# A change to a kernel

A Trainium2 kernel in Tile for eight cores. Each change is traced through the code before it is run; then its result is given, and at the end why.

## The inputs

From the reference program:

~~~python
kernel_name = 'mk_metaformer_d2_conv_nchw1024_r4_6d2b71'
~~~

The reference program's inputs, by name, type and shape, before any split over the cores:

~~~text
x: bfloat16 [16, 256, 16, 16]
L0_conv_conv_w: bfloat16 [8, 8]
L0_conv_conv_b: bfloat16 [8]
L0_conv_gn_w: bfloat16 [8]
L0_conv_gn_b: bfloat16 [8]
L0_ffn_gate_w: bfloat16 [8, 256]
L0_ffn_w1: bfloat16 [8, 512, 256]
L0_ffn_w2: bfloat16 [8, 256, 512]
L0_ffn_w3: bfloat16 [8, 512, 256]
L1_conv_weight: bfloat16 [256, 256]
L1_conv_bias: bfloat16 [256, 1]
L1_ffn_gate_w: bfloat16 [256, 8]
L1_ffn_gate_b: bfloat16 [8]
L1_ffn_w1: bfloat16 [8, 256, 1024]
L1_ffn_b1: bfloat16 [8, 1024]
L1_ffn_w2: bfloat16 [8, 1024, 256]
L1_ffn_b2: bfloat16 [8, 256]
~~~

## The kernel

This version passes the check below. Parts that the changes do not touch are left out, as marked.

~~~python
import heapq
from concourse import mybir
import concourse.bass as bass
from concourse.dve_ops import TENSOR_MUL_SAT
from concourse.kernels.custom_comms.mesh import tile_mesh_allgather_device
BF = mybir.dt.bfloat16
F32 = mybir.dt.float32
F16 = mybir.dt.float16
U32 = mybir.dt.uint32
I32 = mybir.dt.int32
AF = mybir.ActivationFunctionType
OP = mybir.AluOpType
AX = mybir.AxisListType
ET = mybir.EngineType
E = 8
BIG = 3.0e38
HOP = 0.16
SLACK = 0.15
LAG = 0.3
def input_shard_spec():
    return {"x": (("core_a", "core_b", "hbm"), None, None, None)}
def kernel(tc, ins, outs):
    nc = tc.nc
    PS = bass.MemoryType.PSUM
    with (
        tc.tile_pool(name="const", bufs=1) as cp,
        tc.tile_pool(name="work", bufs=1) as wp,
        tc.tile_pool(name="small0", bufs=1) as s0,
        tc.tile_pool(name="small1", bufs=1) as s1,
        tc.tile_pool(name="psum", bufs=1, space=PS) as pp,
    ):
        Kernel(tc, nc, ins, outs[0], cp, wp, (s0, s1), pp).run()
class Kernel:
    def __init__(self, tc, nc, ins, out, cp, wp, sps, pp):
        self.tc, self.nc, self.ins, self.out = tc, nc, ins, out
        self.cp, self.wp, self.sps, self.pp = cp, wp, sps, pp
        self.yrn = 0
        self.done = {}
        self.sides = set()
    def image(self, b):
        self.b, self.sp = b, self.sps[b]
    BANK = {"h": 0, "h1": 2048, "g": 4096, "g1": 6144, "y": 8192, "xg": 10240, "m0": 12288, "m1": 14336}
    def bank(self, shape, dt, name, tag=None):
        tag = tag or name
        return self.pp.tile(shape, dt, name=name, tag=name + tag, offset=self.BANK[tag])
    def ps(self, shape, dt=F32):
        return self.bank(shape, dt, f"m{self.b}")
    def w(self, shape, dt, name, tag=None, bufs=1):
        return self.wp.tile(shape, dt, name=f"{name}{self.b}", tag=f"{tag or name}{self.b}", bufs=bufs)
    def weave(self, streams):
# ... lines 51 to 56 left out
        while heap:
# ... lines 58 to 66 left out
            except StopIteration:
                done[g] = t
                continue
            if y[0] == "spawn":
                n += 1
                bb = y[3] if len(y) > 3 else b
                heapq.heappush(heap, (t + y[2] + LAG * bb, n, bb, y[1], t + y[2]))
            elif y[0] == "mark":
                done[y[1]] = t
            elif y[0] == "join":
                waiting[g] = y[1:]
            else:
                start = max(t, free.get(y[0], 0.0))
                free[y[0]] = start + y[1]
                t = start + y[1] + (SLACK if g in self.sides else HOP) if len(y) == 2 else t + y[2]
            heapq.heappush(heap, (t + LAG * b, i, b, g, t))
    def loads(self):
# ... lines 84 to 92 left out
        self.sm = cp.tile([8, 11], BF, name="sm")
        self.gnb_row = cp.tile([128, 8], BF, name="gnb_row")
        self.gate0_n = cp.tile([8, 256], BF, name="gate0_n")
        self.gate1_b = cp.tile([128, 2, 8], BF, name="gate1_b")
        self.gb_row = cp.tile([1, 8], BF, name="gb_row")
        self.cb_row = cp.tile([1, 256], BF, name="cb_row")
        self.b1_n = cp.tile([128, 1024], BF, name="b1_n")
        self.b2_n = cp.tile([8, 256], BF, name="b2_n")
# ... lines 101 to 111 left out
        self.w1t = cp.tile([128, 2, E, 512], BF, name="w1t", tag="w1t")
        self.w3t = cp.tile([128, 2, E, 512], BF, name="w3t")
        self.w2t = cp.tile([128, 4, E, 256], BF, name="w2t")
        self.cwt = cp.tile([128, 2, 256], BF, name="cwt")
        self.u1 = cp.tile([128, E, 2, 1024], BF, name="u1")
        self.u2 = cp.tile([128, E, 8, 256], BF, name="u2")
# ... lines 118 to 130 left out
    def constants(self):
        nc, cp = self.nc, self.cp
        g, v = nc.gpsimd, nc.vector
        one_f = self.one_f = cp.tile([128, 128], F32, name="one_f")
        v.memset(one_f[:], 1.0)
        idf = self.idf = cp.tile([128, 128], F32, name="idf")
        g.affine_select(out=idf[:], in_=one_f[:], pattern=[[-1, 128]], compare_op=OP.is_equal, fill=0.0, base=0, channel_multiplier=1)
        bdf = self.bdf = cp.tile([128, 16, 8], F32, name="bdf")
# ... lines 139 to 141 left out
        self.negh = cp.tile([128, 4], F32, name="negh")
        v.memset(self.negh[:], -0.5)
        self.onebb = cp.tile([128, 128], BF, name="onebb")
        v.memset(self.onebb[:], 1.0)
        self.yr = []
        for i in range(2):
            t = cp.tile([128, 2, 512], BF, name=f"yr{i}")
            v.memset(t[:], 0.0)
            self.yr.append(t)
        self.pool_s = cp.tile([128, 2, 32], F32, name="pool_s")
        v.memset(self.pool_s[:], 0.0)
    def constants_dve(self):
        nc, cp, v, idf = self.nc, self.cp, self.nc.vector, self.idf
        idb = self.idb = cp.tile([128, 128], BF, name="idb")
        v.tensor_copy(idb[:], idf[:])
        for t in range(2):
            v.reduce_sum(self.pool_s[:, t, t * 8:t * 8 + 8], idf[:].rearrange("p (q w) -> p q w", w=16), axis=AX.X)
            v.reduce_sum(self.pool_s[:, t, 16:32], idf[:].rearrange("p (q w) -> p w q", w=16), axis=AX.X)
        v.tensor_scalar_mul(self.pool_s[:], self.pool_s[:], 1.0 / 16.0)
        self.rep = cp.tile([8, 16, 8], BF, name="rep")
        v.tensor_copy(self.rep[:], idb[0:8, 0:8].unsqueeze(1).to_broadcast([8, 16, 8]))
    def constants_conv(self):
# ... lines 164 to 167 left out
        prm = self.prm = cp.tile([128, 11], F32, name="prm")
        v.tensor_copy(prm[:], rp_ps[:, 0:11])
        self.wbd = cp.tile([128, 16, 8], F32, name="wbd")
        v.tensor_mul(self.wbd[:], self.bdf[:], prm[:, 0:8].unsqueeze(1).to_broadcast([128, 16, 8]))
        self.hb = cp.tile([128, 1], F32, name="hb")
        v.tensor_scalar_mul(self.hb[:], prm[:, 8:9], 0.5)
        self.sgn = cp.tile([128, 2], F32, name="sgn")
# ... lines 175 to 177 left out
    def constants_softmax(self):
        nc, cp, prm = self.nc, self.cp, self.prm
        v = nc.vector
        x12 = cp.tile([128, 5], F32, name="x12")
        e9 = cp.tile([128, 9], F32, name="e9")
        d9 = cp.tile([128, 9], F32, name="d9")
# ... lines 184 to 188 left out
        yield
        v.tensor_scalar(out=d9[:], in0=e9[:], scalar1=-1.0, scalar2=1.0, op0=OP.mult, op1=OP.add)
        yield
        v.reciprocal(d9[:], d9[:])
        yield
        v.scalar_tensor_tensor(out=e9[:], in0=e9[:], scalar=1.0, in1=d9[:], op0=OP.add, op1=OP.mult)
        yield
        v.reduce_sum(x12[:, 1:2], e9[:, 0:8], axis=AX.X)
# ... lines 197 to 204 left out
    def constants_pool(self):
        nc, cp = self.nc, self.cp
        g = nc.gpsimd
        self.iota8 = cp.tile([128, 8], F32, name="iota8")
        g.iota(self.iota8[:], pattern=[[1, 8]], base=0, channel_multiplier=0, allow_small_or_imprecise_dtypes=True)
        self.iota1 = cp.tile([128, 512], F16, name="iota1")
        g.iota(self.iota1[:], pattern=[[1, 512]], base=1, channel_multiplier=0, allow_small_or_imprecise_dtypes=True)
        self.upper = cp.tile([128, 128], BF, name="upper")
        g.affine_select(out=self.upper[:], in_=self.onebb[:], pattern=[[1, 128]], compare_op=OP.is_ge, fill=0.0, base=0, channel_multiplier=-1)
    def constants_gate(self):
        nc, cp = self.nc, self.cp
        v = nc.vector
        gc = self.gc = cp.tile([128, 2, 2, 8], F32, name="gc")
# ... lines 218 to 227 left out
        for k in range(2):
            v.scalar_tensor_tensor(out=gc[:, :, k], in0=sg[:, 0:16].rearrange("p (l e) -> p l e", l=2), scalar=-1.0 / 256.0, in1=gc[:, :, k], op0=OP.mult, op1=OP.add)
        self.gateb = cp.tile([128, 8], F32, name="gateb")
        v.tensor_copy(self.gateb[:], sg[:, 16:24])
        yield
    def constants_mid(self):
        nc, cp = self.nc, self.cp
        cw = self.bank([128, 512], F32, "side", "xg")
        for k in range(2):
            nc.tensor.matmul(cw[:, 0:256], lhsT=self.onebb[:], rhs=self.cwt[:, k], start=(k == 0), stop=(k == 1))
        nc.tensor.matmul(cw[:, 256:512], lhsT=self.onebb[0:1, :], rhs=self.cb_row[:], start=True, stop=True)
        for k in range(2):
            nc.vector.scalar_tensor_tensor(out=self.cwt[:, k], in0=cw[:, 0:256], scalar=-1.0 / 256.0, in1=self.cwt[:, k], op0=OP.mult, op1=OP.add)
        self.cb_bc = cp.tile([128, 256], BF, name="cb_bc")
        nc.scalar.copy(self.cb_bc[:], cw[:, 256:512])
        yield "P", 0.4
        yield "V", 0.7
        yield "A", 0.3
        bp = self.bank([128, 10, 8], BF, "side", "xg")
        for f in range(10):
            nc.tensor.transpose(bp[:, f], (self.b1_n[0:8, f * 128:(f + 1) * 128] if f < 8 else self.b2_n[:, (f - 8) * 128:(f - 7) * 128]), self.idb[0:8, 0:8])
        self.bT = cp.tile([128, 10, 8], F32, name="bT")
        nc.scalar.copy(self.bT[:], bp[:])
        yield "P", 0.3
        yield "A", 0.2
    def exp_nonpos(self, dst, src, shape, tag, bias=0.0):
        nc = self.nc
        t = self.sp.tile(shape, F32, name=tag)
        nc.scalar.activation(t[:], src, AF.Tanh, scale=0.5, bias=bias)
        d = self.sp.tile(shape, F32, name=tag + "d")
        nc.vector.tensor_scalar(out=d[:], in0=t[:], scalar1=-1.0, scalar2=1.0, op0=OP.mult, op1=OP.add)
        nc.vector.reciprocal(d[:], d[:])
        nc.vector.scalar_tensor_tensor(out=dst, in0=t[:], scalar=1.0, in1=d[:], op0=OP.add, op1=OP.mult)
    def stats(self, mv, src, n):
        st = self.sp.tile([128, 4, 6], F32, name="st")
        for t in range(n):
            self.nc.vector.bn_stats(st[:, t], src[:, t])
        for t in range(n):
            self.nc.vector.bn_aggr(mv[:, t, 0:2], st[:, t])
    def rstd_dve(self, mv, nm, eps):
        v = self.nc.vector
        v.tensor_scalar_add(mv[:, :, 1], mv[:, :, 1], eps)
        v.tensor_scalar_mul(nm, mv[:, :, 0], -1.0)
    def rstd_pool(self, mv, nm):
        g = self.nc.gpsimd
        g.tensor_tensor(out=mv[:, :, 1], in0=mv[:, :, 1], in1=self.negh[:, 0:2], op=OP.pow)
        g.tensor_mul(mv[:, :, 2], nm, mv[:, :, 1])
    def norm_act(self, dst, src, mv):
        self.nc.scalar.activation(dst, src, AF.Identity, bias=mv[:, 2:3], scale=mv[:, 1:2])
    def norm_dve(self, dst, src, mv):
        self.nc.vector.tensor_scalar(out=dst, in0=src, scalar1=mv[:, 1:2], scalar2=mv[:, 2:3], op0=OP.mult, op1=OP.add)
    def transposes(self, tp, src, ident, ks=(0, 1)):
        for k in ks:
            for t in range(2):
                self.nc.tensor.transpose(tp[:, k, t * 128:(t + 1) * 128], src[:, t, k * 128:(k + 1) * 128], ident[:])
    def conv0(self):
# ... lines 284 to 286 left out
        mv0, nm = sp.tile([128, 4, 3], F32, name="mv0"), sp.tile([128, 4], F32, name="nm0")
        mvb = [mv0[:, 2 * b:2 * b + 2] for b in range(2)]
        nmb = [nm[:, 2 * b:2 * b + 2] for b in range(2)]
        xnk = [self.wp.tile([128, 2, 256], F32, name=f"xnk{b}", tag=f"tmp{b}") for b in range(2)]
# ... lines 291 to 301 left out
        xn = cp.tile([128, 4, 256], F32, name="xn")
        pl = self.wp.tile([128, 2, 4, 2, 16], F32, name="pl")
        sg = self.wp.tile([128, 2, 4, 2, 16], F32, name="sg")
# ... lines 305 to 311 left out
        def means(b):
            for k in range(2):
                for t in range(2):
                    o = (2 * b + k) * 32
                    T.matmul(pp[:, o:o + 32], lhsT=xnk[b][:, t, k * 128:(k + 1) * 128], rhs=self.pool_s[:, t], start=(t == 0), stop=(t == 1))
        def gates(r):
            cps = self.bank([128, 512], F32, f"m{r}")
            T.matmul(cps[:, 0:128], lhsT=self.wbd[:].rearrange("p g o -> p (g o)"), rhs=pl[:, r].rearrange("p q c d -> p (q c d)"), start=True, stop=True)
            a.activation(sg[:, r].rearrange("p q c d -> p (q c d)"), cps[:, 0:128], AF.Tanh, bias=self.hb[:], scale=0.5)
# ... lines 321 to 328 left out
        gts = [[self.wp.tile([128, 4, 256], F32, name=f"gt{b}", tag=f"pe{b}")] for b in range(2)]
        u0, u1 = gts[0][0], gts[1][0]
        def rows(w, q):
            return w[:, q, 0].unsqueeze(3).to_broadcast([128, q.stop - q.start, 16, 16])
        def cols(w, q):
            return w[:, q, 1].unsqueeze(2).to_broadcast([128, q.stop - q.start, 16, 16])
        def px(x, q):
            return x[:, q].rearrange("p q (h w) -> p q h w", h=16)
        halves = [slice(0, 2), slice(2, 4)]
        v.tensor_scalar_add(sg[:, 1, :, 0], sg[:, 1, :, 0], 1.0)
        v.tensor_scalar(out=sg[:, 1, :, 1], in0=sg[:, 1, :, 1], scalar1=1.0, scalar2=self.sgn[:, 0:1], op0=OP.add, op1=OP.mult)
        sm = self.constants_softmax()
        for q in halves:
# ... lines 342 to 352 left out
        mvg = sp.tile([128, 2, 4, 2], F32, name="mvg")
        A, Bc, rs = (sp.tile([128, 2, 4], F32, name=n) for n in ("A", "Bc", "rs"))
        st = sp.tile([128, 4, 6], F32, name="st")
# ... lines 356 to 363 left out
        ym = sp.tile([128, 4], F32, name="ym")
# ... lines 365 to 368 left out
        junk = self.wp.tile([128, 256], F32, name="junk", tag="xhT0")
# ... lines 370 to 372 left out
        ms = sp.tile([128, 4], F32, name="ms")
        g.tensor_mul(ms[:], mvg[:, 0, :, 0], mvg[:, 0, :, 0])
        g.tensor_sub(rs[:, 0], mvg[:, 0, :, 1], ms[:])
        g.tensor_scalar(out=rs[:, 0], in0=rs[:, 0], scalar1=0.0, scalar2=16e-5, op0=OP.max, op1=OP.add)
        g.tensor_tensor(out=rs[:, 0], in0=rs[:, 0], in1=self.negh[:], op=OP.pow)
        v.tensor_scalar_mul(A[:, 1], rs[:, 1], self.sgn[:, 1:2])
        cf = sp.tile([128, 2, 4], F32, name="cf")
# ... lines 380 to 384 left out
        bw = [self.wp.tile([128, 4, 128], F32, name=f"bw{r}", tag=f"bw{r}") for r in range(2)]
        wps = [self.bank([128, 4, 256], F32, "hg"[b]) for b in range(2)]
        def weigh(r, q):
            a.activation(bw[r][:, q], self.bdm, AF.Identity, scale=cf[:, r, q:q + 1])
            T.matmul(wps[q // 2][:, 2 * (q % 2)], lhsT=bw[r][:, q], rhs=(u0, u1)[r][:, q], start=(r == 1), stop=(r == 0))
        weigh(1, 0)
        yr, yb = sp.tile([4, 16], F32, name="yrm"), sp.tile([4, 16, 8], F32, name="yb")
# ... lines 392 to 395 left out
        s6 = sp.tile([128, 12], F32, name="s6")
        yd = sp.tile([128, 4], F32, name="yd")
        v.tensor_mul(Bc[:, 1], mvg[:, 1, :, 0], cf[:, 1])
        v.tensor_sub(yd[:], ym[:], yp[:, 128:132])
        v.tensor_scalar(out=s6[:, 8:12], in0=Bc[:, 1], scalar1=-1.0, scalar2=self.gx, op0=OP.mult, op1=OP.add)
        v.tensor_scalar(out=A[:, 0], in0=rs[:, 0], scalar1=self.prm[:, 9:10], scalar2=None, op0=OP.mult)
        self.exp_nonpos(s6[:, 0:4], yd[:], [128, 4], "e2")
        weigh(1, 2)
        v.tensor_mul(Bc[:, 0], mvg[:, 0, :, 0], A[:, 0])
        v.tensor_mul(cf[:, 0], A[:, 0], s6[:, 0:4])
        v.tensor_scalar(out=Bc[:, 0], in0=Bc[:, 0], scalar1=-1.0, scalar2=self.prm[:, 10:11], op0=OP.mult, op1=OP.add)
        v.tensor_mul(s6[:, 4:8], Bc[:, 0], s6[:, 0:4])
        T.matmul(yp[:, 132:144], lhsT=self.bdm, rhs=s6[:], start=True, stop=True)
        weigh(1, 3)
        yi, hc = sp.tile([128, 4], F32, name="yi"), sp.tile([128, 4], F32, name="hc")
        v.reciprocal(yi[:], yp[:, 132:136])
        v.tensor_mul(cf[:, 0], cf[:, 0], yi[:])
        v.tensor_mul(hc[:], yp[:, 136:140], yi[:])
        v.tensor_add(hc[:], hc[:], yp[:, 140:144])
        v.tensor_scalar_mul(hc[:], hc[:], 0.5)
        th = [self.wp.tile([128, 2, 256], F32, name=f"th{b}", tag=f"tmp{b}") for b in range(2)]
        x1T = [self.wp.tile([128, 2, 256], F32, name=f"x1T{b}") for b in range(2)]
        x1p = [self.bank([128, 2, 256], F32, f"m{b}") for b in range(2)]
        for q in range(4):
            weigh(0, q)
        for q in range(4):
            b, k = q // 2, q % 2
            a.activation(th[b][:, k], wps[b][:, 2 * k], AF.Tanh, bias=hc[:, q:q + 1], scale=0.5)
            v.scalar_tensor_tensor(out=th[b][:, k], in0=th[b][:, k], scalar=1.0, in1=xn[:, q], op0=OP.add, op1=OP.mult)
            v.scalar_tensor_tensor(out=x1T[b][:, k], in0=th[b][:, k], scalar=0.5, in1=self.xin[b][:, 1, k], op0=OP.mult, op1=OP.add)
            for t in range(2):
                T.transpose(x1p[b][:, t, k * 128:(k + 1) * 128], x1T[b][:, k, t * 128:(t + 1) * 128], self.idf[:])
            self.warm(1, "xg")
        return x1p, x1T
    def warm(self, n, tag):
        junk = self.bank([128, 512], F32, "warm", tag)
        for _ in range(n):
            self.nc.tensor.matmul(junk[:], lhsT=self.idb[:], rhs=self.w1t[:, 0, 0], start=True, stop=True)
    def front(self):
        nc = self.nc
        x1p, x1T = self.conv0()
        mv = self.sp.tile([128, 4, 3], F32, name="mvf")
        nm = self.sp.tile([128, 4], F32, name="nm0")
        xh = [self.wp.tile([128, 2, 256], BF, name=f"xh{b}") for b in range(2)]
        lp = self.bank([128, 512], F32, "xg")
        for b in range(2):
            self.logits(0, b, x1T[b], lp)
        self.warm(5, "h")
        for b in range(2):
            m = mv[:, 2 * b:2 * b + 2]
            n = nm[:, 2 * b:2 * b + 2]
            self.stats(m, x1p[b], 2)
            self.rstd_dve(m, n, 1e-5)
            self.rstd_pool(m, n)
        r = self.choose(0, lp, mv, 2)
        for t in range(2):
            self.norm_act(xh[0][:, t], x1p[0][:, t], mv[:, t])
        self.warm(2, "h")
        for b in range(2):
            r["pe"].append(self.wp.tile([128, 2, E, 256], BF, name=f"pe{b}"))
            r["pwT"].append(self.wp.tile([128, 4, 256], BF, name=f"pwT{b}"))
        self.positions(r)
        for b in range(2):
            self.build(r, b, 2, None)
        for t in range(2):
            self.norm_act(xh[1][:, t], x1p[1][:, t], mv[:, 2 + t])
        self.x1b = [self.wp.tile([128, 2, 256], BF, name=f"x1b{b}") for b in range(2)]
        self.x1l = [self.wp.tile([128, 2, 256], BF, name=f"x1l{b}", tag=("pl", "sg")[b]) for b in range(2)]
        for b in range(2):
            nc.gpsimd.tensor_copy(self.x1b[b][:], x1T[b][:])
            nc.gpsimd.tensor_sub(self.x1l[b][:], x1T[b][:], self.x1b[b][:])
        self.warm(6, "h")
        return xh, r
    def joint_stream(self, xh, r):
        yield from self.load(0, 0, r["ci"][0:1], {b: r["co"][0:1, b] for b in range(2)}, r)
        side = self.side0(r)
        self.sides.add(side)
        yield "spawn", side, 1.0
        yield from self.ffn0(xh, r, side)
    def side0(self, r):
        gens = [self.constants_mid()]
        self.sides.add(gens[0])
        yield "spawn", gens[0], 6.0
        yield from self.chances(r)
        for b in range(2):
            gens.append(self.place(r, b))
            self.sides.add(gens[-1])
            yield "spawn", gens[-1], 0.1
        yield "join", *gens
    def second(self, tails):
        yield "join", *tails
        r = self.choose(1, self.lp, [m[2] for m in self.mids], 2)
        yield "V", 1.4
        self.warm(1, "h")
        yield "P", 0.2
        for b in range(2):
            r["pe"].append(self.wp.tile([128, 2, E, 256], BF, name=f"pe{b}"))
            r["pwT"].append(self.wp.tile([128, 4, 256], BF, name=f"pwT{b}"))
        self.positions(r)
        yield "V", 1.4, 0.6
        side = self.side1(r)
        self.sides.add(side)
        yield "spawn", self.image_stream(0, r, side), 0.0, 0
        yield "spawn", side, 1.5
        yield "spawn", self.image_stream(1, r, side), 0.2, 1
    def side1(self, r):
        yield from self.chances(r)
        for b in range(2):
            yield from self.place(r, b)
    def image_stream(self, b, r, side):
        engines = (ET.PE, ET.Activation, ET.DVE)
        yield from self.load(1, b, r["ci"][0:1, b], {b: r["co"][0:1, b]}, r, engines[b:])
        if b == 1:
            yield "", 0.0, 6.0
            for e in range(2):
                self.build(r, b, e, None)
                yield "V", 0.4, 1.0
            yield "join", "ffn10"
        x3T, xh3, _ = self.mids[b]
        yield from self.ffn1(b, xh3, r, side, x3T)
    def logits(self, l, b, xT, lp):
        for t in range(2):
            for k in range(2):
                o = (2 * b + t) * 8
                self.nc.tensor.matmul(lp[:, o:o + 8], lhsT=xT[:, k, t * 128:(t + 1) * 128], rhs=self.gc[:, l, k], start=(k == 0), stop=(k == 1))
    def choose(self, l, lp, mv, nb):
        nc, sp = self.nc, self.sp
        v, n = nc.vector, 2 * nb
        lg = sp.tile([128, n, 8], F32, name=f"lg{nb}")
        if l == 0:
            v.tensor_copy(lg[:].rearrange("p t e -> p (t e)"), lp[:, 0:8 * n])
        else:
            for t in range(n):
                v.scalar_tensor_tensor(out=lg[:, t], in0=lp[:, t * 8:t * 8 + 8], scalar=mv[t // 2][:, t % 2, 1:2], in1=self.gateb[:], op0=OP.mult, op1=OP.add)
        mx = sp.tile([128, n, 8], F32, name=f"mx{nb}")
        ix = sp.tile([128, n, 8], U32, name=f"ix{nb}")
        for t in range(n):
            v.max(mx[:, t], lg[:, t])
        for t in range(n):
            v.max_index(ix[:, t], mx[:, t], lg[:, t])
        oh = sp.tile([128, n, 2, 8], F32, name=f"oh{nb}")
        v.tensor_tensor(out=oh[:], in0=self.iota8[:].unsqueeze(1).unsqueeze(1).to_broadcast([128, n, 2, 8]), in1=ix[:, :, 0:2].unsqueeze(3).to_broadcast([128, n, 2, 8]), op=OP.is_equal)
        mk = sp.tile([128, n, 8], BF, name=f"mk{nb}")
        v.tensor_add(mk[:], oh[:, :, 0], oh[:, :, 1])
        rp = self.bank([128, 512], F32, "y")
        for b in range(nb):
            o, m0, m1 = 24 * b, mk[:, 2 * b], mk[:, 2 * b + 1]
            nc.tensor.matmul(rp[:, o + 16:o + 24], lhsT=self.onebb[:], rhs=m0, start=True, stop=False)
            nc.tensor.matmul(rp[:, o + 16:o + 24], lhsT=self.onebb[:], rhs=m1, start=False, stop=True)
            nc.tensor.matmul(rp[:, o:o + 8], lhsT=self.upper[:], rhs=m0, start=True, stop=True)
            nc.tensor.matmul(rp[:, o + 8:o + 16], lhsT=self.onebb[:], rhs=m0, start=True, stop=False)
            nc.tensor.matmul(rp[:, o + 8:o + 16], lhsT=self.upper[:], rhs=m1, start=False, stop=True)
        return {"l": l, "nb": nb, "mx": mx, "oh": oh, "mk": mk, "rp": rp, "mv": mv, "pe": [], "pwT": []}
    def positions(self, r):
        nc, sp = self.nc, self.sp
        v, nb, rp = nc.vector, r["nb"], r["rp"]
        n = 2 * nb
        rp4 = rp[:, 0:24 * nb].rearrange("p (b e) -> p b e", e=24)
        rk = rp4[:, :, 0:16].rearrange("p b (t e) -> p b t e", t=2)
        ci = sp.tile([1, 8] if r["l"] == 0 else [1, nb, 8], I32, name=f"ci{r['l']}")
        co = sp.tile([1, nb, 8], I32, name=f"co{nb}")
        cn = sp.tile([128, nb, 8], F32, name=f"cn{nb}")
        cs = sp.tile([128, nb, 8], F32, name=f"cs{nb}")
        if r["l"] == 1:
            v.tensor_scalar(out=ci[:], in0=rp4[0:1, :, 16:24], scalar1=1.0, scalar2=None, op0=OP.max)
        else:
            v.tensor_copy(cn[:], rp4[:, :, 16:24])
            v.scalar_tensor_tensor(out=ci[:], in0=cn[0:1, 0], scalar=1.0, in1=cn[0:1, 1], op0=OP.max, op1=OP.max)
        lpos = sp.tile([128, nb, 2, 8], F32, name=f"lpos{nb}")
        v.tensor_mul(lpos[:], rk, r["mk"][:].rearrange("p (b t) e -> p b t e", t=2))
        r.update(ci=ci, co=co, lpos=lpos)
        for b in range(nb):
            if b == 0 or r["l"] == 0:
                self.build(r, b, 0, None)
        if r["l"] == 1:
            v.tensor_copy(cn[:], rp4[:, :, 16:24])
        for b in range(nb):
            v.tensor_tensor_scan(cs[:, b], self.one_f[:, 0:8], cn[:, b], 0.0, op0=OP.mult, op1=OP.add)
        v.tensor_sub(cs[:], cs[:], cn[:])
        v.tensor_copy(co[:], cs[0:1])
        for b in range(nb):
            if b == 0 or r["l"] == 0:
                self.build(r, b, 1, None)
        gpe = sp.tile([128, nb, 2, 8], F32, name=f"gpe{nb}")
        v.tensor_add(gpe[:], rk, cs[:].unsqueeze(2).to_broadcast([128, nb, 2, 8]))
        r["gpe"] = gpe
    def build(self, r, b, e, sd):
        i = b if r["nb"] == 2 else 0
        for t in range(2):
            o, src = r["pe"][i][:, t, e], self.iota1[:, 0:256]
            if sd is not None:
                o, src = o.shape_from_register(sd), src.shape_from_register(sd)
            self.nc.vector.tensor_scalar(out=o, in0=src, scalar1=r["lpos"][:, i, t, e:e + 1], scalar2=None, op0=OP.is_equal)
    def chances(self, r):
        nc, sp = self.nc, self.sp
        v, nb, l = nc.vector, r["nb"], r["l"]
        n = 2 * nb
        mx, mv = r["mx"], r["mv"]
        gpo = sp.tile([128, n, 2], F32, name=f"gpo{nb}")
        gpt = sp.tile([128, n, 2, 8], F32, name=f"gpt{nb}")
        v.tensor_mul(gpt[:], r["oh"][:], r["gpe"][:].rearrange("p b t e -> p (b t) e").unsqueeze(2).to_broadcast([128, n, 2, 8]))
        dx = sp.tile([128, n, 8], F32, name=f"dx{nb}")
        v.tensor_sub(dx[:], mx[:], mx[:, :, 0:1].to_broadcast([128, n, 8]))
        v.reduce_sum(gpo[:], gpt[:], axis=AX.X)
        yield "V", 0.4
        if l == 0:
            v.tensor_mul(dx[:], dx[:], mv[:, :, 1:2].to_broadcast([128, n, 8]))
            yield "V", 0.1
        ex = sp.tile([128, n, 8], F32, name=f"ex{nb}")
        t = sp.tile([128, n, 8], F32, name=f"et{nb}")
        d = sp.tile([128, n, 8], F32, name=f"ed{nb}")
        nc.scalar.activation(t[:], dx[:], AF.Tanh, scale=0.5)
        yield "A", 0.11
        v.tensor_scalar(out=d[:], in0=t[:], scalar1=-1.0, scalar2=1.0, op0=OP.mult, op1=OP.add)
        yield "V", 0.1
        v.reciprocal(d[:], d[:])
        yield "V", 0.25
        v.scalar_tensor_tensor(out=ex[:], in0=t[:], scalar=1.0, in1=d[:], op0=OP.add, op1=OP.mult)
        yield "V", 0.1
        se = sp.tile([128, n], F32, name=f"se{nb}")
        v.reduce_sum(se[:], ex[:], axis=AX.X)
        if l == 0:
            s2 = sp.tile([128, n], F32, name="s2")
            v.tensor_add(s2[:], ex[:, :, 0], ex[:, :, 1])
            v.scalar_tensor_tensor(out=se[:], in0=se[:], scalar=1e-8, in1=s2[:], op0=OP.mult, op1=OP.add)
            yield "V", 0.3
        yield "V", 0.1
        v.reciprocal(se[:], se[:])
        pr = sp.tile([128, n, 2], F32, name=f"pr{nb}")
        yield "V", 0.1
        v.tensor_mul(pr[:], ex[:, :, 0:2], se[:].unsqueeze(2).to_broadcast([128, n, 2]))
        yield "V", 0.1
        r.update(gpo=gpo, pr=pr)
    def place(self, r, b):
        nc, v, l = self.nc, self.nc.vector, r["l"]
        i = b if r["nb"] == 2 else 0
        gpo, pr = r["gpo"], r["pr"]
        for t in range(2):
            pw = self.wp.tile([128, 2, 512], BF, name="pw", bufs=2)
            q = 2 * i + t
            for j in range(2):
                v.tensor_scalar(out=pw[:, j], in0=self.iota1[:], scalar1=gpo[:, q, j:j + 1], scalar2=pr[:, q, j:j + 1], op0=OP.is_equal, op1=OP.mult)
                yield "V", 0.33
            yield "", 0.0, 1.2
            tp = self.bank([128, 4, 128], F32, "side", "xg") if l == 0 else self.ps([128, 4, 128])
            for c in range(4):
                for j in range(2):
                    nc.tensor.matmul(tp[:, c], lhsT=pw[:, j, c * 128:(c + 1) * 128], rhs=self.idb[:], start=(j == 0), stop=(j == 1))
            nc.scalar.copy(r["pwT"][i][:, :, t * 128:(t + 1) * 128], tp[:])
            yield "P", 0.6
            yield "A", 0.48
    def load(self, l, b, ci, cos, r, engines=(ET.PE, ET.Activation, ET.DVE)):
        shapes = [self.load_shapes(l, b, ci, en) for en in engines]
        vo = r.setdefault("vo", {})
        for i, co in cos.items():
            shapes.append(self.load_offsets(vo, i, co))
        for g, dt in zip(shapes, (0.0, 0.0, 0.1, 0.4, 0.5)):
            yield "spawn", g, dt
        yield "join", *shapes[:len(engines)]
    def load_shapes(self, l, b, ci, en):
        nc = self.nc
        _, c = nc.values_load_multi_w_load_instructions(ci, engines=(en,), min_val=1, max_val=256, skip_runtime_bounds_check_because="counts of 256 tokens, at least 1")
        eng = {ET.DVE: nc.vector, ET.PE: nc.tensor, ET.Activation: nc.scalar}[en]
        sets = {
            (0, ET.PE): {0: lambda n: [(1, n)], 8: lambda n: [(2, n)], 16: lambda n: [(1, 2 * n)]},
            (0, ET.Activation): {16: lambda n: [(1, 2 * n), (512, 2)], 0: lambda n: [(1, 2 * n)]},
            (0, ET.DVE): {0: lambda n: [(1, n)], 16: lambda n: [(1, 2 * n)]},
            (1, ET.PE): {0: lambda n: [(1, n)], 16: lambda n: [(0, n)]},
            (1, ET.Activation): {0: lambda n: [(1, n)], 16: lambda n: [(1, n), (256, 4)]},
            (1, ET.DVE): {0: lambda n: [(1, n)], 16: lambda n: [(1, n), (256, 2)]},
        }[l, en]
        for o, shape in sets.items():
            for h in range(2):
                r = range(4 * h, 4 * h + 4)
                eng.move_shape([eng.shape_register(o + 8 * b + i) for i in r], [shape(c[i]) for i in r])
        yield {ET.DVE: "V", ET.PE: "P", ET.Activation: "A"}[en], {ET.DVE: 0.6, ET.PE: 0.6, ET.Activation: 1.0}[en]
    def load_offsets(self, vo, b, co):
        _, o = self.nc.values_load_multi_w_load_instructions(co, engines=(ET.Pool,), min_val=0, max_val=512, skip_runtime_bounds_check_because="sums of counts of 512 choices")
        vo[b] = o
        yield "G", 0.7
    def ffn0(self, xh, r, side):
        nc, wp = self.nc, self.wp
        T, S, V, G = nc.tensor, nc.scalar, nc.vector, nc.gpsimd
# ... lines 679 to 685 left out
        def gather(e):
            xp = self.bank([128, 2, 512], F32, "xx", "m0")
            sr, so, s2 = T.shape_register(e), T.shape_register(8 + e), S.shape_register(16 + e)
            for k in range(2):
                for b in range(2):
                    for t in range(2):
                        T.matmul(xp[:, k].rearrange("p (c b) -> p c b", b=2)[:, :, b].shape_from_register(so), lhsT=xh[b][:, t, k * 128:(k + 1) * 128], rhs=pe[b][:, t, e].shape_from_register(sr), start=(t == 0), stop=(t == 1))
            xg = xgs[e] = wp.tile([128, 2, 512], BF, name="xgs", bufs=2)
            S.activation(xg[:].shape_from_register(s2), xp[:].shape_from_register(s2), AF.Copy)
        def up(e, p, which):
            sr, s2, v2 = T.shape_register(16 + e), S.shape_register(16 + e), V.shape_register(16 + e)
            if which == 0:
                both = self.bank([128, 2, 512], F32, "up", "h")
                ps = [both[:, f] for f in range(2)]
            else:
                ps = [self.bank([128, 512], F32, "up", n)[:] for n in ("g", "g1")]
            w = (self.w1t, self.w3t)[which]
# ... lines 703 to 706 left out
            if which == 0:
                si = ups[e, p] = wp.tile([128, 2, 512], BF, name="si", bufs=2)
                S.activation(si[:].shape_from_register(s2), both[:].shape_from_register(s2), AF.Silu)
            else:
                if p == 0:
                    acts[e] = wp.tile([128, 4, 512], BF, name="aa", tag="a1", bufs=2)
                for f in range(2):
                    V.custom_op(TENSOR_MUL_SAT, out=acts[e][:, 2 * p + f].shape_from_register(v2), in0=ps[f].shape_from_register(v2), in1=ups[e, p][:, f].shape_from_register(v2), s0=BIG, s1=-BIG)
        def down(e, k):
            sr, sa = T.shape_register(16 + e), S.shape_register(e)
            yp = self.bank([128, 512], F32, "yy", "h" if (e, k) == (E - 1, 1) else "y")
            for f in range(4):
                T.matmul(yp[:].shape_from_register(sr), lhsT=self.w2t[:, f, e, k * 128:(k + 1) * 128], rhs=acts[e][:, f].shape_from_register(sr), start=(f == 0), stop=(f == 3))
            S.activation(self.yr[e % 2][:, k].shape_from_register(sa), yp[:].shape_from_register(sa), AF.Copy)
        def pack(e, b):
            G.tensor_copy(yTp[b][:, :, bass.ds(vo[b][e], 256)], self.yr[e % 2][:].rearrange("p k (c b) -> p k c b", b=2)[:, :, :, b])
# ... lines 723 to 725 left out
        for e in range(E):
# ... lines 727 to 732 left out
            if e + 3 < E:
                self.build(r, 0, e + 3, V.shape_register(e + 3))
                yield "V", 0.3, 0.0
            if e + 1 < E:
# ... lines 737 to 747 left out
            yield "P", 0.26, 0.26
            yield "V", 0.45, 0.0
            if e > 0:
                down(e - 1, 1)
                yield "P", 0.26, 0.26
                yield "A", 0.21, 0.0
                pack(e - 1, 0)
                pack(e - 1, 1)
                yield "G", 1.1, 0.0
            if e + 3 < E:
                self.build(r, 1, e + 3, V.shape_register(e + 3))
                yield "V", 0.3, 0.0
        ys = []
        for b in range(2):
            self.image(b)
            ys.append(self.w([128, 4, 256], BF, "ys", tag="tmp"))
        def transpose(b, half):
            tp = self.bank([128, 2, 256], BF, "tp", "h1" if half == b else "h")
            for q in range(2):
                for k in range(2):
                    c = (2 * half + q) * 128
                    T.transpose(tp[:, q, k * 128:(k + 1) * 128], yTp[b][:, k, c:c + 128], self.idb[:])
            return tp
        op0 = [self.bank([128, 256], F32, "op", n) for n in ("m0", "m1")]
        op1 = self.bank([128, 2, 256], F32, "op", "g")
        ops = [[o[:] for o in op0], [op1[:, t] for t in range(2)]]
        def residual(b):
            for t in range(2):
                for k in range(2):
                    for x in (self.x1b[b], self.x1l[b]):
                        T.matmul(ops[b][t][:, k * 128:(k + 1) * 128], lhsT=x[:, k, t * 128:(t + 1) * 128], rhs=self.idb[:], start=(x is self.x1b[b] and k == 0 and (b == 0 or t == 0)), stop=False)
        def scatter(b, half):
            for t in range(2):
                for q in (2 * half, 2 * half + 1):
                    T.matmul(ops[b][t], lhsT=pwT[b][:, q, t * 128:(t + 1) * 128], rhs=ys[b][:, q], start=False, stop=(q == 3 and (b == 0 or t == 1)))
        def scatter_T(b, half):
            for k in range(2):
                for q in (2 * half, 2 * half + 1):
                    T.matmul(opT[b][:, k], lhsT=ys[b][:, q, k * 128:(k + 1) * 128], rhs=pwT[b][:, q], start=(k == 0 and q == 0), stop=(k == 1 and q == 3))
        residual(0)
        for k in range(2):
            down(E - 1, k)
            yield "P", 0.6
        yield "join", side
        tp = [transpose(b, 0) for b in range(2)]
        S.copy(ys[0][:, 0:2], tp[0][:])
        V.tensor_copy(ys[1][:, 0:2], tp[1][:])
        for b in range(2):
            pack(E - 1, b)
        opT = [self.bank([128, 2, 256], F32, "opT", n) for n in ("y", "g1")]
        self.cvp = {0: self.bank([128, 2, 256], F32, "cvp", "xg")}
        def tail(b):
            if b == 0:
                self.conv_x1(0)
            else:
                residual(1)
            scatter(b, 0)
            scatter_T(b, 0)
            yield "P", 0.9 + 0.5 * b, 0.0
            tp = transpose(b, 1)
            yield "P", 0.25
            V.tensor_copy(ys[b][:, 2:4], tp[:])
            yield "V", 0.34
            scatter(b, 1)
            yield "P", 0.5
            scatter_T(b, 1)
            yield "P", 0.5, 0.0
            yield from self.mid(b, ops[b], opT[b])
        self.mids = [None, None]
        tails = [tail(b) for b in range(2)]
        for b in range(2):
            yield "spawn", tails[b], 0.8 + 0.6 * b, b
        yield "spawn", self.second(tails), 5.0
    def conv_x1(self, b):
        for t in range(2):
            for k in range(2):
                self.nc.tensor.matmul(self.cvp[b][:, t], lhsT=self.x1b[b][:, k, t * 128:(t + 1) * 128], rhs=self.cwt[:, k], start=(t == 0 and k == 0), stop=False)
    def ffn1(self, b, xh, r, side, out):
        nc, wp, pp = self.nc, self.wp, self.pp
        yTp = self.w([128, 2, 768], BF, "yTp")
        T, S, V, G = nc.tensor, nc.scalar, nc.vector, nc.gpsimd
        xgs, acts = {}, {}
        pe, pwT = r["pe"][b], r["pwT"][b]
        def gather(e):
            xp = self.bank([128, 2, 256], F32, "xg")
            sr, sv = T.shape_register(8 * b + e), V.shape_register(16 + 8 * b + e)
            for k in range(2):
                for t in range(2):
                    T.matmul(xp[:, k].shape_from_register(sr), lhsT=xh[:, t, k * 128:(k + 1) * 128], rhs=pe[:, t, e].shape_from_register(sr), start=(t == 0), stop=(t == 1))
            xg = xgs[e] = wp.tile([128, 2, 256], BF, name="xgs1", tag="xgs", bufs=2)
            if e == 0:
                sa = S.shape_register(8 * b)
                for k in range(2):
                    S.activation(xg[:, k].shape_from_register(sa), xp[:, k].shape_from_register(sa), AF.Copy)
                return
            V.tensor_scalar(out=xg[:].shape_from_register(sv), in0=xp[:].shape_from_register(sv), scalar1=1.0, scalar2=None, op0=OP.mult)
        def up_pe(ps, f, e, stop):
            sr = T.shape_register(8 * b + e)
            for k in range(2):
                T.matmul(ps.shape_from_register(sr), lhsT=self.u1[:, e, k, f * 128:(f + 1) * 128], rhs=xgs[e][:, k].shape_from_register(sr), start=(k == 0), stop=(stop and k == 1))
        def up4(e):
            sr, sr0, s4 = T.shape_register(8 * b + e), T.shape_register(16 + 8 * b + e), S.shape_register(16 + 8 * b + e)
            ps = self.bank([128, 4, 256], F32, "h")
            acts[e] = wp.tile([128, 8, 256], BF, name="a1", bufs=2)
            for f in range(4):
                up_pe(ps[:, f], f, e, False)
                T.matmul(ps[:, f].shape_from_register(sr), lhsT=self.b1_n[:, f * 128:(f + 1) * 128], rhs=self.idb[:, e:e + 1].to_broadcast([128, 256]).shape_from_register(sr0), start=False, stop=True)
            S.activation(acts[e][:, 0:4].shape_from_register(s4), ps[:].shape_from_register(s4), AF.Silu)
        def up2(e, p):
            sa = S.shape_register(8 * b + e)
            ps = self.bank([128, 2, 256], F32, "up1", ("g", "g1")[p])
            for i in range(2):
                up_pe(ps[:, i], 4 + 2 * p + i, e, True)
            for i in range(2):
                f = 4 + 2 * p + i
                S.activation(acts[e][:, f].shape_from_register(sa), ps[:, i].shape_from_register(sa), AF.Silu, bias=self.bT[:, f, e:e + 1])
        ypk = {}
        def down_pe(e):
            sr = T.shape_register(8 * b + e)
            yp = ypk[e] = self.bank([128, 2, 256], F32, "y")
            a = acts.pop(e)
            for k in range(2):
                c = slice(k * 128, (k + 1) * 128)
                for f in range(8):
                    T.matmul(yp[:, k].shape_from_register(sr), lhsT=self.u2[:, e, f, c], rhs=a[:, f].shape_from_register(sr), start=(f == 0), stop=(f == 7))
        def down_out(e):
            sv = V.shape_register(8 * b + e)
            yr = self.yr[self.yrn % 2][:, self.yrn // 2 % 2].rearrange("p (k c) -> p k c", k=2)
            self.yrn += 1
            yp = ypk.pop(e)
            for k in range(2):
                V.tensor_scalar(out=yr[:, k].shape_from_register(sv), in0=yp[:, k].shape_from_register(sv), scalar1=self.bT[:, 8 + k, e:e + 1], scalar2=None, op0=OP.add)
            G.tensor_copy(yTp[:, :, bass.ds(r["vo"][b][e], 256)], yr)
        def down(e):
            down_pe(e)
            down_out(e)
        gather(0)
        if b == 0:
            for _ in self.load_shapes(1, 1, r["ci"][0:1, 1], ET.PE):
                pass
        yield "P", 0.15
        yield "A", 0.28
        for e in range(E):
            up4(e)
            yield "P", 0.4
            yield "A", 0.28, 0.0
            if e + 1 < E:
                gather(e + 1)
                yield "P", 0.15, 0.15
                yield "V", 0.18, 0.0
            if e + 2 < E:
                self.build(r, b, e + 2, V.shape_register(8 * b + e + 2))
                yield "V", 0.3, 0.0
            for p in range(2):
                up2(e, p)
                yield "P", 0.13, 0.13
                yield "A", 0.38, 0.0
            if e > 0:
                down(e - 1)
                yield "P", 0.5
                yield "V", 0.36, 0.0
                yield "G", 0.6, 0.0
        yield "mark", f"ffn1{b}"
        yield "", 0.0, 0.3
        ys = self.w([128, 4, 256], BF, "ys", tag="tmp")
        def transpose(half):
            tp = self.ps([128, 2, 256], BF) if half == 0 else self.bank([128, 2, 256], BF, "xg")
            for q in range(2):
                for k in range(2):
                    c = (2 * half + q) * 128
                    T.transpose(tp[:, q, k * 128:(k + 1) * 128], yTp[:, k, c:c + 128], self.idb[:])
            return tp
        yield "join", side
        down_pe(E - 1)
        tp = transpose(0)
        down_out(E - 1)
        S.copy(ys[:, 0:2], tp[:])
        yield "P", 0.75
        yield "A", 0.16, 0.5
        yield "A", 0.48, 0.0
        yield "G", 0.6
        mine = self.w([128, 2, 256], BF, "mine", tag="xhT")
        if b == 0:
            both = self.ps([128, 2, 256])
            op_ = [both[:, h] for h in range(2)]
        else:
            op_ = [self.ps([128, 256])[:], self.bank([128, 256], F32, "y")[:]]
        def scatter(h, half):
            c = slice(h * 128, (h + 1) * 128)
            for q in (2 * half, 2 * half + 1):
                T.matmul(op_[h], lhsT=ys[:, q, c], rhs=pwT[:, q], start=(q == 0 and (b == 1 or h == 0)), stop=(q == 3 and (b == 1 or h == 1)))
        for h in range(2):
            scatter(h, 0)
        yield "P", 0.53, 0.0
        tp = transpose(1)
        V.tensor_copy(ys[:, 2:4], tp[:])
        yield "P", 0.25
        yield "V", 0.34
        scatter(0, 1)
        if b == 0:
            scatter(1, 1)
        yield "P", 0.27, 0.27
        self.finish(b, 0, mine, out, op_[0])
        if b == 1:
            scatter(1, 1)
        yield "V", 0.34, 0.0
        self.finish(b, 1, mine, out, op_[1])
        yield "V", 0.34, 0.0
    def mid(self, b, op_, opT):
        nc = self.nc
        v, g = nc.vector, nc.gpsimd
        mv = self.sp.tile([128, 2, 3], F32, name="mv", bufs=2)
        nm = self.sp.tile([128, 2], F32, name="nm")
        def stats(mv, src, eps):
            st = self.sp.tile([128, 4, 6], F32, name="st")
            for t in range(2):
                v.bn_stats(st[:, t], src[t])
                yield "V", 0.34, 0.34
            for t in range(2):
                v.bn_aggr(mv[:, t, 0:2], st[:, t])
            self.rstd_dve(mv, nm[:], eps)
            yield "V", 0.4, 0.45
        o2T = self.w([128, 2, 256], BF, "o2T", tag="xhT")
        for k in range(2):
            nc.scalar.copy(o2T[:, k], opT[:, k])
            yield "A", 0.27, 0.0
        yield from stats(mv, op_, 1e-6)
        g.tensor_tensor(out=mv[:, :, 1], in0=mv[:, :, 1], in1=self.negh[:, 0:2], op=OP.pow)
        yield "G", 0.7, 0.0
        if b == 1:
            self.cvp[1] = self.bank([128, 2, 256], F32, "cvp", "h1")
            self.conv_x1(1)
        if b == 0:
            self.warm(1, "h")
        for t in range(2):
            for k in range(2):
                nc.tensor.matmul(self.cvp[b][:, t], lhsT=o2T[:, k, t * 128:(t + 1) * 128], rhs=self.cwt[:, k], start=False, stop=(t == 1 and k == 1))
        if b == 0:
            self.warm(2, "h")
        yield "P", 0.5 + 0.3 * b, 0.0
# ... lines 988 to 992 left out
        for t in range(2):
            v.scalar_tensor_tensor(out=acc3[:, t], in0=self.cvp[b][:, t], scalar=mv[:, t, 1:2], in1=accb[:, t], op0=OP.mult, op1=OP.add)
            yield "V", 0.4, 0.4
        mv = self.sp.tile([128, 2, 3], F32, name="mv", bufs=2)
        yield from stats(mv, [acc3[:, t] for t in range(2)], 1e-5)
        self.rstd_pool(mv, nm[:])
        yield "G", 0.85, 0.0
# ... lines 1000 to 1017 left out
    def finish(self, b, h, mine, x3T, op_):
        nc = self.nc
        nc.vector.tensor_add(mine[:, h], x3T[:, h], op_)
        if not hasattr(self, "every"):
            self.every = self.cp.tile([128, 2, 2, 8, 256], BF, name="every", tag="w1t")
        tile_mesh_allgather_device(self.tc, self.every[:, b, h], mine[:, h], "R p f -> S p R f", replica_groups=[list(range(8))])
        nc.sync.dma_start(
            out=self.out.rearrange("(r b) (k p) h w -> b k p r (h w)", b=2, k=2)[b, h],
            in_=self.every[:, b, h])
    def run(self):
        self.loads()
        self.constants()
        with self.tc.manual_schedule(engines={ET.PE, ET.Activation, ET.DVE, ET.Pool}):
            state = self.front()
            self.weave([(0.0, 0, self.joint_stream(*state))])
~~~

## The check

Each version is built for the chip and then run in the instruction-level simulator with its race detector on. The run must end, and the outputs must be finite and agree with the reference within bounds. A version can fail by a data race, a semaphore race, a deadlock, NaN or inf, wrong values, a read of memory that it has not written, or a refusal by the build. The simulator fills memory that was never written with NaN and refuses most reads of bytes that still belong to an earlier tile. Tile gives a tile its slot at its first write; tiles of one tag take their slots in the order in which the code first writes them, while other ready work may be reordered; a deadlock over slots is found when the kernel is built.

## Change 1, to the kernel above

~~~diff
--- before.py
+++ after.py
@@ -493,20 +493,24 @@
             r["pwT"].append(self.wp.tile([128, 4, 256], BF, name=f"pwT{b}"))
         self.positions(r)
         yield "V", 1.4, 0.6
-        side = self.side1(r)
-        self.sides.add(side)
-        yield "spawn", self.image_stream(0, r, side), 0.0, 0
+        places = [self.place(r, b) for b in range(2)]
+        side = self.side1(r, places)
+        self.sides.update([side] + places)
+        yield "spawn", self.image_stream(0, r, places[0]), 0.0, 0
         yield "spawn", side, 1.5
-        yield "spawn", self.image_stream(1, r, side), 0.2, 1
-    def side1(self, r):
+        yield "spawn", self.image_stream(1, r, places[1]), 0.2, 1
+    def side1(self, r, places):
         yield from self.chances(r)
-        for b in range(2):
-            yield from self.place(r, b)
+        yield "spawn", places[0], 0.0
+        yield "spawn", places[1], 6.0
     def image_stream(self, b, r, side):
-        engines = (ET.PE, ET.Activation, ET.DVE)
-        yield from self.load(1, b, r["ci"][0:1, b], {b: r["co"][0:1, b]}, r, engines[b:])
-        if b == 1:
-            yield "", 0.0, 6.0
+        cos = {b: r["co"][0:1, b]}
+        if b == 0:
+            yield from self.load(1, b, r["ci"][0:1, b], cos, r)
+        else:
+            yield from self.load(1, b, r["ci"][0:1, b], cos, r, (ET.Activation,))
+            yield "", 0.0, 5.0
+            yield from self.load_shapes(1, b, r["ci"][0:1, b], ET.DVE)
             for e in range(2):
                 self.build(r, b, e, None)
                 yield "V", 0.4, 1.0
@@ -835,8 +839,8 @@
                 for t in range(2):
                     T.matmul(xp[:, k].shape_from_register(sr), lhsT=xh[:, t, k * 128:(k + 1) * 128], rhs=pe[:, t, e].shape_from_register(sr), start=(t == 0), stop=(t == 1))
             xg = xgs[e] = wp.tile([128, 2, 256], BF, name="xgs1", tag="xgs", bufs=2)
-            if e == 0:
-                sa = S.shape_register(8 * b)
+            if e < 2 and e <= 1 - b:
+                sa = S.shape_register(8 * b + e)
                 for k in range(2):
                     S.activation(xg[:, k].shape_from_register(sa), xp[:, k].shape_from_register(sa), AF.Copy)
                 return
@@ -894,7 +898,10 @@
             if e + 1 < E:
                 gather(e + 1)
                 yield "P", 0.15, 0.15
-                yield "V", 0.18, 0.0
+                if b == 0 and e == 0:
+                    yield "A", 0.28, 0.0
+                else:
+                    yield "V", 0.18, 0.0
             if e + 2 < E:
                 self.build(r, b, e + 2, V.shape_register(8 * b + e + 2))
                 yield "V", 0.3, 0.0
~~~

### Trace

1. The diff, hunk by hunk.
 - `second`: two `place` generators are made up front and all three side generators go into `self.sides`. Image stream b now receives `places[b]` as its `side`.
 - `side1`: after `chances` it spawns `places[0]` at 0.0 and `places[1]` at 6.0 in place of running both in line. Touched: tag `pw` (2 bufs), the PSUM bank from `self.ps`, `pwT`.
 - `image_stream`: image 1 loads only Activation shapes at first, and the DVE shapes after a 5.0 delay, before its two full-width builds.
 - `gather` in `ffn1`: image 0's e=1 copy moves from DVE to ScalarE (bank `xg`, tag `xgs`, ScalarE shape registers). Image 1's e=0 stays on ScalarE.
 - the `ffn1` loop: the cost yield for that gather changes from V to A.

2. Gather condition. `e < 2 and e <= 1 - b` gives e=0,1 for b=0 and e=0 for b=1. `sa = S.shape_register(8 * b + e)` gives registers 0, 1 and 8. Table `(1, ET.Activation)` fills `0: lambda n: [(1, n)]` at `o + 8 * b + i`, so registers 0..7 hold image 0 and 8..15 image 1. The operands `xg[:, k]` and `xp[:, k]` are 256-wide rows cut to n. Loop k=0,1 writes both halves, which `up_pe` reads through its own n-column register. ScalarE may read PSUM and write a bf16 SBUF tile. The ScalarE load for image 0 is joined before `ffn1`, so register 1 is set.

3. Does e=1 on ScalarE create a circular wait? ScalarE order at e=0 is the `up4` Silu, copy of `xg` for e=1, then `up2` Silus. The copy needs the gather(1) matmuls, and those need `xg` bank released by the copy of gather(0), earlier on ScalarE. `up2(0)` needs only `xgs[0]`. `xgs` has two buffers, so e=1 takes a slot of layer 0's gathers, whose readers were issued long before. All dependencies point backwards.

4. DVE shape registers for image 1. `(1, ET.DVE)` writes 8..15 and 24..31. Image 0 uses 0..7 and 16..23; `ffn0` uses `V.shape_register(e + 3)` and `16 + e`, again below 8 and 16..23. So the later load overwrites none in use. First readers are `build(r, 1, 2, V.shape_register(10))` and `gather(1)` through register 25, both inside `ffn1`, after the `yield from self.load_shapes(...)`. The two builds before it pass `None`. PE registers for image 1 are still loaded inside image 0's `ffn1`, and image 1 joins `"ffn10"` first.

5. Is `ci` still there for the late read? `ci1` is allocated once in `positions`, in a bufs=1 pool with its own name; no printed tile reuses it. The offsets: `load` with one engine makes shapes = [ScalarE, offsets]. The zip spawns both, and the join covers `shapes[:1]`. `vo[1]` is set by a generator spawned at 0.1, far before image 1's first `down_out`.

6. Joins on generators not yet spawned. `ffn1` issues `yield "join", side` with `places[b]`. `done` gets a generator only at its StopIteration, and `"join", "ffn10"` already names something absent when waited on. The polling lines of `weave` are left out, so nothing further is claimed there. `pwT[0]` and `pwT[1]` are therefore written before their scatters.

7. Tag `pw`. Tiles in order: p0t0, p0t1, p1t0, p1t1, over two slots. p1t0 needs p0t0's matmuls, and p1t1 needs p0t1's. Can the two places overlap? Each `t` costs about 0.96+1.2+0.75+0.63=3.54, so place 0 lasts about 7.1 uncontended while place 1 begins 6.0 later; yes, at the end. But p0t1's matmuls are issued about 5.7 after the start, and p1t0 reuses p0t0, finished at about 2.2. p1t1 starts after about 9.5. Every reuse meets an already issued reader.

8. Bank of place 1. The spawn has no fourth field, so `bb` is the parent's b, which is 0 along joint_stream, `second` and `side1`. On that basis `self.ps` gives `m0` for both places, as before. Previously image 0's join covered both places; now it covers only place 0. Image 0's tail uses `m0` twice: `transpose(0)`, and `both`, which lives over several yields from `scatter(h, 0)` until `finish(b, 1, ...)`. Question: can place 1's second `tp` be issued while `both` is open? On that manual order its matmuls would wait for `both` to be released, while scatter(1,1) stands later on PE: a deadlock.

9. The cost numbers, from the time the streams are spawned. Image 0: loads end near 1.2, gather near 2.4 (ScalarE also loads image 1's shapes). e=0 advances 0.56+0.15+0.26=0.97, and e=1..7 advance 0.56+0.15+0.26+0.66=1.63 each, 11.4 in all: about 14.8, more with place's PE work of 0.6 each in the queue. Then 0.3, the join, 0.91+0.5+0.76=2.17, and `both` opens near 17.3 without contention, about 18.5 with it.

10. Place 1: side at 1.5, `chances` sums to 1.26 plus eight SLACKs of 0.15, so it ends near 4.0 to 4.5. Place 1 starts near 10 to 10.5. Its first `tp` is at +2.16, its second at +3.54+2.16=5.7: about 15.7 uncontended, perhaps 17.4 with DVE, PE and ScalarE contention. That precedes the opening of `both` by roughly 1 to 1.6. Each `tp` is written and copied out within one segment, with no yield between, and so is image 0's `transpose(0)`, so their mutual order is harmless.

11. Contention links the two: PE work by place 1 also delays image 0's P yields, and image 1's start after the mark delays the tail further. The margin is small but has the right sign. The exact heap treatment is in lines left out.

12. Data after place 1: image 1 scatters only after joining `places[1]`. Place 1's `gpo` and `pr` come from `chances`, which completes before either spawn. No new tile is added, so space is unchanged, and the semaphores are generated from the tile accesses.

13. Weighing. No certain fault is found: registers, tiles and reads all have earlier writers. The riskiest new access is place 1's second `tp` in `m0` against `both`. It is kept apart by `yield "spawn", places[1], 6.0` and the modelled costs, not by a join; were it to fall inside, ahead of `scatter(1, 1)`, the build would find a slot deadlock. The estimate puts it before the window, so the forecast is a pass with that reservation.

Verdict before the run: it passes the check (chance of passing: 71 in 100).

### Result

The version passed the check.

## Why change 1 passed

A near version read memory that it had not written, or went out of bounds:

~~~text
concourse.bass_interp.WorkerFailure: Worker process crashed during simulation: 1 (exit code 1), 3 (exit code 1), 4 (exit code 1), 5 (exit code 1), 6 (exit code 1), 7 (exit code 1), 8 (exit code 1)
Worker 1 raised RuntimeError: Attempt to read data for psum tensor xg_1816 (id: 124) accessed memory that's potentially conflicting with
- xg_1758 (line 45, id: 122)
~~~

From that version to this one:

~~~diff
--- before.py
+++ after.py
@@ -841,5 +841,5 @@
             xg = xgs[e] = wp.tile([128, 2, 256], BF, name="xgs1", tag="xgs", bufs=2)
             if e < 2 and e <= 1 - b:
-                sa = S.shape_register(8 * b)
+                sa = S.shape_register(8 * b + e)
                 for k in range(2):
                     S.activation(xg[:, k].shape_from_register(sa), xp[:, k].shape_from_register(sa), AF.Copy)
~~~

The easiest place to break is the moved copy in `gather`. For image 0 at e=1 the matmuls write `xp[:, k].shape_from_register(sr)` with `sr = T.shape_register(8 * b + e)`, so each half holds count-of-expert-1 columns. The ScalarE copy must read the same count. `sa = S.shape_register(8 * b + e)` does that: the table `(1, ET.Activation): {0: lambda n: [(1, n)], ...}` puts image 0's counts in registers 0 to 7, and `load` joins that generator before `ffn1` starts.

The near version has `S.shape_register(8 * b)`, so the e=1 copy is cut to expert 0's count. Where expert 0 has more tokens than expert 1, the copy reads columns of the new `xg` tile that its matmuls did not write. They still hold the earlier tile of that bank. The message says this: a read of `xg_1816` meets bytes of `xg_1758`. Workers 1 and 3 to 8 crashed, and only worker 1's message is printed; nothing printed says why worker 2 is not listed. Fewer tokens for expert 0 would not make the copy right either, since `up_pe` reads expert 1's count of columns from `xgs[e]` and the copy would leave some of them unwritten. The check's own rule, refusal of bytes that still belong to an earlier tile, decides it.

In the passing kernel before the change the copy stood under `if e == 0`, where `8 * b` and `8 * b + e` are equal.

On a chip. No chip run of this version is shown, and a pass in the simulator leaves that open.

The trace in hindsight. The forecast was right. Step 2 decided it: registers 0, 1 and 8, matched with the table, although it did not spell out the stale read that a wrong register would cause. Steps 4 to 6 closed the late DVE load, `ci` and the joins soundly as far as printed lines go. Step 3's "released by the copy of gather(0), earlier on ScalarE" holds. Steps 8 to 11 rest on a guess: the place of `place 1`'s second `tp` relative to `both` depends on the left-out lines of `weave` and on estimated contention. The pass settles that no slot deadlock arose in the built order; it does not confirm the times given. Two details of the trace are false, and neither changes the verdict. Step 5 says that the generator for `vo[1]` is spawned at 0.1, but with one engine it is second in the zip with `(0.0, 0.0, 0.1, 0.4, 0.5)` and is spawned at 0.0. Step 9 gives e=7 the same 1.63 as e=1 to 6, but `if e + 1 < E` skips the gather there, so e=7 advances 1.48, the sum is about 11.3, and the uncontended margin before `both` is about 1.4, not 1.6.

To carry over. When a copy cut by a shape register is extended from one expert to several, check that its register index follows the expert just as the producing matmul's does; a larger count reads columns that the producer did not write.
